# A change to a kernel

A Trainium2 kernel in raw Bass. Each change is traced through the code before it is run; then its result is given, and at the end why.

## The inputs

The reference program's inputs, by name, type and shape:

~~~text
x: float32 [8, 512, 512]
itok_B_0_15: int32 [8]
itok_B_34_63: int32 [8]
fside_Bx16xSxS_0: float32 [8, 16, 512, 512]
itok_B_0_7: int32 [8]
condB_dt: float32 [8]
mask_Bx1xSxS_bk0: bool [8, 1, 512, 512]
L0_cond_down_W: float32 [128, 512]
L0_cond_down_b: float32 [128]
L0_cond_up_W: float32 [512, 128]
L0_cond_up_b: float32 [512]
L0_cond_expert_W: float32 [16, 128, 128]
L0_cond_expert_b: float32 [16, 128]
L0_cond_domain_emb: float32 [16, 128]
L0_cond_ln_gamma: float32 [512]
L0_cond_ln_beta: float32 [512]
L1_cond_W_ada: float32 [512, 1024]
L1_cond_b_ada: float32 [1024]
L1_cond_Wq: float32 [512, 512]
L1_cond_bq: float32 [512]
L1_cond_Wk: float32 [512, 512]
L1_cond_bk: float32 [512]
L1_cond_Wv: float32 [512, 512]
L1_cond_bv: float32 [512]
L1_cond_Wo: float32 [512, 512]
L1_cond_bo: float32 [512]
L1_cond_W1: float32 [512, 2048]
L1_cond_b1: float32 [2048]
L1_cond_W2: float32 [2048, 512]
L1_cond_b2: float32 [512]
L1_cond_g2: float32 [512]
L1_cond_beta2: float32 [512]
L2_cond_Wi: float32 [8, 512, 2048]
L2_cond_bi: float32 [8, 2048]
L2_cond_Wo: float32 [8, 2048, 512]
L2_cond_bo: float32 [8, 512]
L2_cond_gamma: float32 [8, 512]
L2_cond_beta: float32 [8, 512]
L3_cond_A_grid: float32 [2, 512, 512]
L3_cond_B_grid: float32 [3, 512, 512]
~~~

## The kernel

This version passes the check below. Parts that the changes do not touch are left out, as marked.

~~~python
import math
from contextlib import ExitStack
import numpy as np
import concourse.bass as bass
from concourse import mybir
ALU = mybir.AluOpType
ACT = mybir.ActivationFunctionType
F32 = mybir.dt.float32
F16 = mybir.dt.float16
BF16 = mybir.dt.bfloat16
I32 = mybir.dt.int32
U8 = mybir.dt.uint8
LINKS_A = 18
LINKS_B = 134
P = 128
B, S, D = 8, 512, 512
T = S // P
C = D // P
NE0, A = 16, 128
H, HD = 16, 32
G = H // 4
FF = 2048
NF = FF // P
# ... lines 24 to 35 left out
        for key, bank in order:
# ... lines 37 to 41 left out
def rsqrt_steps(dve, link, v, y, a, seed_bits, v_bits, fused=True):
    link(dve.tensor_scalar(seed_bits, v_bits, -0.5, RSQRT_SEED, ALU.mult, ALU.add))
    for _ in range(3):
        link(dve.tensor_tensor(a, y, y, ALU.mult))
        if not fused:
            link(dve.tensor_tensor(a, a, v, ALU.mult))
            link(dve.tensor_scalar(a, a, -0.5, 1.5, ALU.mult, ALU.add))
            link(dve.tensor_tensor(y, a, y, ALU.mult))
            continue
        link(dve.scalar_tensor_tensor(out=a, in0=a, scalar=-0.5, in1=v, op0=ALU.mult, op1=ALU.mult))
        link(dve.scalar_tensor_tensor(out=y, in0=a, scalar=1.5, in1=y, op0=ALU.add, op1=ALU.mult))
# ... lines 53 to 55 left out
NR = 3
def pv_parts(u):
    return [(v, kb) for v in range(NQ // 2) for kb in range(T) if 2 * v + 3 + kb // 2 == u]
BESIDE = {0: [("v", 2), ("xT", 0), ("xT", 1)], 1: [("v", 3), ("xT", 2), ("xT", 3)],
          2: [("down",), ("q", 1)], 3: [("expert",), ("k", 1)], 4: [("up", 0), ("up", 1)],
          5: [("R", 0), ("up", 2), ("up", 3)], 6: [("q", 2)], 7: [("k", 2)], 9: [("R", 1)], 10: [("q", 3)],
          11: [("k", 3)], 13: [("R", 2)], 17: [("R", 3)]}
ACT_AFTER = {0: 3, 1: 3, 3: 2, 5: 0, 6: 3, 9: 0, 10: 3, 13: 0, 17: 0}
DVE_AFTER = {4: 2, 5: 2}
ACT_L0 = {9: (("scale0", 0), ("scale0", 1)), 10: (("scale0", 2), ("scale0", 3)),
# ... lines 66 to 72 stand in the diff
        if u < NQ:
            order += [(("S", u, i), i) for i in range(4)]
        for v, kb in pv_parts(u):
            if v % 2 == 0 and kb == 0:
                order.append((("ctx", v // 2), 7))
        keys = [("T", u - 2, 3)] if 1 < u <= NQ + 1 else []
        keys += BESIDE.get(u, []) + ([("T", u - 1, i) for i in range(3)] if 0 < u <= NQ else [])
        for key in keys:
# ... lines 81 to 83 left out
def attention_pass(nc, a, ada_rows, x2_dram):
    order = [(("q", 0), 4), (("k", 0), 5), (("v", 0), 6), (("v", 1), 7)]
    order += attention_slots()
    order += [(("x1T", c), 4 + c) for c in range(C)]
    order += [(("wo", t), t) for t in range(T)]
    banks = Banks(order, ("ctx",))
    with ExitStack() as ctx:
        def sb(name, shape, dt):
            return ctx.enter_context(nc.sbuf_tensor(name, shape, dt))
        def sem(name):
            return ctx.enter_context(nc.semaphore(name))
        wq, wk, wv, wo = ([sb(f"w{n}_{h}", [P, C, D], F16) for h in ("hi", "lo")] for n in "qkvo")
        wdown = [sb(f"wdown_{h}", [P, C, A], F16) for h in ("hi", "lo")]
        wup = [sb(f"wup_{h}", [P, D], F16) for h in ("hi", "lo")]
        wexp = [sb(f"wexp_{h}", [P, A], F16) for h in ("hi", "lo")]
        ident = sb("ident", [P, P], F32)
        ident_bf = sb("ident_bf", [P, P], BF16)
        down_b = sb("down_b", [P, 1], F32)
        bq, bk, bv = (sb(f"b{n}", [P, C], F32) for n in "qkv")
        up_b, ln_g, ln_b, bo = (sb(n, [P, D], F32) for n in ("up_b", "ln_g", "ln_b", "bo"))
        ada = sb("ada", [P, 2, D], F32)
        dom = sb("dom", [P, B], I32)
# ... lines 106 to 108 left out
        dom_at = sb("dom_at", [1, B], I32)
# ... lines 110 to 113 left out
        xin = sb("xin", [P, T, D], F32)
        x1 = sb("x1", [P, T, D], F32)
        xT = [sb(f"xT_{h}", [P, C, S], F16) for h in ("hi", "lo")]
# ... lines 117 to 124 left out
        tiles = sb("tiles", [P, 4 * NR, S], F32)
        nmax = sb("nmax", [P, 2, 4], F32)
        rsum = sb("rsum", [P, T, H], F32)
        rinv = sb("rinv", [P, T, 4], F32)
        rinv_x = sb("rinv_x", [P, T, P], F32)
        rinv_T = sb("rinv_T", [P, S], F32)
        ctx32 = sb("ctx32", [P, S], F32)
# ... lines 132 to 138 stand in the diff
        steps = sb("steps", [P, B], F32)
        freq = sb("freq", [P, 2], F32)
        ang = sb("ang", [P, C, B], F32)
        turns = sb("turns", [P, C, B], F32)
        emb = sb("emb", [P, C, B], F32)
        w_ada = bias[:, 0:4, :, :].rearrange("p n t s -> p n (t s)")
        b_ada = x1[0:B, 0:2, :].rearrange("p t d -> p (t d)")
        rows = x1[0:B, 2:4, :].rearrange("p t d -> p (t d)")
        stats = sb("stats", [P, T, 6], F32)
        mv = sb("mv", [P, T, 2], F32)
        var = sb("var", [P, T], F32)
        rstd = sb("rstd", [P, T], F32)
        shift = sb("shift", [P, T], F32)
# ... lines 152 to 158 stand in the diff
        ident_set = sem("ident_set")
        weights_split = sem("weights_split")
        x_in = sem("x_in")
        mask_in = sem("mask_in")
        expert_in = sem("expert_in")
        ada_in = sem("ada_in")
        bias_in = [sem(f"bias{i}_in") for i in range(NB)]
# ... lines 166 to 169 left out
        stats_ready = sem("stats_ready")
        first_full = sem("first_tiles_full")
# ... lines 172 to 177 left out
        ada_full = sem("ada_full")
        rows_ready = sem("ada_rows_ready")
# ... lines 180 to 186 left out
        g_split = sem("g_split")
        e_split = sem("e_split")
        v32_ready = sem("v32_ready")
        xb_ready = sem("xb_ready")
# ... lines 191 to 197 stand in the diff
        x1_ready = sem("x1_ready")
        x1b_ready = sem("x1b_ready")
        prob_ready = sem("prob_ready")
        pT_ready = [sem("pT_first_two_ready"), sem("pT_last_two_ready")]
# ... lines 202 to 210 left out
        chain = sem("dve_chain")
        carrier = sem("wait_carrier")
        sp_carrier = sem("sp_wait_carrier")
        block = ctx.enter_context(nc.Block())
        BEGUN = {"vector": (pT_ready[0], ctx_ready, scored, ctx_split),
                 "scalar": (x2_out, prob_ready, pT_ready[1], v32_ready), "tensor": (pv_done,)}
        base = {s: 1 for sems in BEGUN.values() for s in sems}
        base |= {xT_split: C, hid_ready: 2, y_ready: T, x1T_split: C, x2_ready: T}
        def begin(eng, name):
            for s in BEGUN[name]:
                eng.sem_inc(s, 1)
        def read_by(key):
            name, k = key[0], key[-1] if len(key) > 1 else 0
            return {"xT": (xT_split, C, k), "down": (hid_ready, 2, 0), "expert": (hid_ready, 2, 1),
                    "up": (y_ready, T, k), "x1T": (x1T_split, C, k), "q": (q32_ready, C, k),
# ... lines 226 to 228 left out
        def claim(pe, it, key):
# ... lines 230 to 235 left out
            pe.wait_ge(signal, base.get(signal, 0) + it * per + (0 if banks.first[key] else k + 1))
            return psum[bank]
        def arrived(eng, it, key):
            bank, before, _ = banks.place[key]
            eng.wait_ge(full[bank], it * banks.uses[bank] + before + 1)
            return psum[bank]
        def full_of(key):
            return full[banks.place[key][0]]
        FIRST = [("xT", c) for c in range(C)] + [("down",), ("expert",)] + [("up", t) for t in range(T)]
        FIRST += [("x1T", c) for c in range(C)]
        FIRST_BANK = {key: i if i < 6 else i - 6 for i, key in enumerate(FIRST)}
        def before_it(it):
            return 0 if it is None else it + 1
        def l0_tile(eng, it, key):
            if it is None:
                eng.wait_ge(first_full, FIRST.index(key) + 1)
                return psum[FIRST_BANK[key]]
            return arrived(eng, it, key)
        WEIGHTS = [("down_WT", wdown), ("up_WT", wup), ("Wq", wq), ("Wk", wk), ("Wv", wv), ("Wo", wo)]
        VECS = [(down_b[:, :], a["down_b"]), (bq[:, :], a["bq"]), (bk[:, :], a["bk"]), (bv[:, :], a["bv"]),
                (up_b[:, :], a["up_b"].partition_broadcast(P)), (ln_g[:, :], a["ln_g"].partition_broadcast(P)),
                (ln_b[:, :], a["ln_b"].partition_broadcast(P)), (bo[:, :], a["bo"].partition_broadcast(P))]
# ... lines 258 to 265 stand in the diff
            sp.dma_start(steps_i[:, :], a["steps"].partition_broadcast(P)).then_inc(steps_in, 16)
            sp.dma_start(freq[:, :], a["freqs"]).then_inc(steps_in, 16)
            sp.dma_start(dom[:, :], a["dom"].partition_broadcast(P)).then_inc(dom_in, 16)
            def load_x(seq, t):
                sp.dma_start(xin[:, t, :], a["x"][seq, t * P:(t + 1) * P, :]).then_inc(x_in, 16)
# ... lines 271 to 273 left out
                sp.dma_start(exp_vec[:, :], a["exp_vec"][e]).then_inc(expert_in, 16)
            def load_ada(seq):
                sp.dma_start(ada[:, :, :], ada_rows[seq].rearrange("(k d) -> k d", k=2).partition_broadcast(P)).then_inc(ada_in, 16)
            def load_mask(seq):
# ... lines 278 to 308 stand in the diff
                    sp.wait_ge(scored, 1 + it * (T * H) + max(0, 2 * (n - NB) + 2))
                    u, h = n // 2, 4 * (n // 8) + 2 * (n % 2)
                    src = a["bias"][it, h:h + 2, (u % T) * P:(u % T + 1) * P, :].rearrange("h p s -> p h s")
                    sp.dma_start(bias[:, n % NB, :, :], src).then_inc(bias_in[n % NB], 16)
# ... lines 313 to 315 left out
                sp.sem_inc(sp_carrier, 1)
                for t in range(T):
                    sp.wait_ge(x1b_ready, it * T + t + 1)
                    sp.sem_inc(sp_carrier, 1)
                    load_x(nxt, t)
                sp.wait_ge(x1_ready, it * T + T)
# ... lines 322 to 328 left out
        def _(pool):
            pool.memset(ident[:, :], 0.0).then_inc(ident_set, 1)
            pool.wait_ge(ident_set, 1)
            pool.affine_select(out=ident[:, :], in_=ident[:, :], compare_op=ALU.not_equal, fill=1.0, base=0,
                               pattern=[[-1, P]], channel_multiplier=1).then_inc(ident_set, 1)
            pool.wait_ge(ident_set, 2)
            pool.tensor_copy(ident_bf[:, :], ident[:, :]).then_inc(ident_set, 1)
            pool.wait_ge(vec_in, 16 * len(VECS))
            count = [0]
            def pool_link(base, ins):
                count[0] += 1
                ins.then_inc(pool_chain, 1)
                pool.wait_ge(pool_chain, base + count[0])
            def rstd_of_norm(base, q, which):
                def link(ins):
                    pool_link(base, ins)
                    pool.sem_inc(pool_carrier, 1)
                pool.wait_ge(stats_ready, q * (2 * T) + (which + 1) * T)
                pool.sem_inc(pool_carrier, 1)
                link(pool.tensor_scalar(var[:, :], mv[:, :, 1], 1e-5, None, ALU.add))
                rsqrt_steps(pool, link, var[:, :], rstd[:, :], newt[:, :], rstd[:, :].bitcast(I32),
                            var[:, :].bitcast(I32), fused=False)
                link(pool.tensor_scalar(newt[:, :], mv[:, :, 0], -1.0, None, ALU.mult))
                pool.tensor_tensor(shift[:, :], newt[:, :], rstd[:, :], ALU.mult).then_inc(rstd_ready, 1)
            def up_bias(it):
                q = before_it(it)
                pool.wait_ge(x_in, q * 64 + 64)
                l0_tile(pool, it, ("xT", C - 1))
                for t in range(T):
                    pool.tensor_tensor(xin[:, t, :], xin[:, t, :], up_b[:, :], ALU.add).then_inc(xb_ready, 1)
# ... lines 359 to 380 stand in the diff
                count[0] = 0
                for t in range(T):
                    pool.wait_ge(x2_ready, it * T + t + 1)
                    pool.wait_ge(x1_ready, it * T + t + 1)
                    pool.tensor_tensor(x1[:, t, :], xin[:, t, :], bo[:, :], ALU.add).then_inc(x1b_ready, 1)
                pool.wait_ge(mask_ready, it * 1 + 1)
                for u in range(NQ):
# ... lines 388 to 393 left out
                    if u == 10:
                        rstd_of_norm(base, it + 1, 0)
                    if u in (11, 12):
                        gain(it, base, 0, 2 * u - 22)
                        gain(it, base, 0, 2 * u - 21)
                rstd_of_norm(base, it + 1, 1)
                pool.wait_ge(ada_in, it * 16 + 32)
                for t in range(T):
                    gain(it, base, 1, t)
        @block.tensor
        def _(pe):
# ... lines 405 to 410 left out
            def transposes(bank, c):
                for t in range(T):
                    mm = pe.transpose(bank[:, t * P:(t + 1) * P], xin[:, t, c * P:(c + 1) * P], ident[:, :])
                return mm
            def l0_products(it, key):
                q = before_it(it)
                name, i = key[0], key[-1]
                bank = psum[FIRST_BANK[key]] if it is None else claim(pe, it, key)
                if name == "xT":
                    pe.wait_ge(x_in, q * 64 + 64)
                    mm = transposes(bank, i)
                if name == "x1T":
                    pe.wait_ge(x1_ready, q * T + T)
                    mm = transposes(bank, i)
                if name == "down":
                    pe.wait_ge(xT_split, q * C + C)
                    for c in range(C):
                        mm = three(bank[:, :], [w[:, c, :] for w in wdown], [x[:, c, :] for x in xT], c == 0, c == C - 1)
                if name == "expert":
                    pe.wait_ge(expert_ready, q + 1)
                    pe.wait_ge(g_split, q + 1)
                    mm = three(bank[:, :], [w[:, :] for w in wexp], hT, True, True)
                if name == "up":
                    pe.wait_ge(e_split, q + 1)
                    mm = three(bank[:, :], [x[:, i * P:(i + 1) * P] for x in hT], [w[:, :] for w in wup], True, True)
                mm.then_inc(first_full if it is None else full_of(key), 1)
            for key in FIRST[:-C]:
                if key == ("down",):
                    pe.wait_ge(weights_split, 2)
                l0_products(None, key)
            pe.wait_ge(emb_ready, 2)
            pe.wait_ge(w_ada_in, 32)
            for i in range(2):
                for c in range(C):
# ... lines 445 to 457 stand in the diff
                        else:
                            w = [p[:, c, m * P:(m + 1) * P] for p in (wq if name == "q" else wk)]
                            x = [p[:, c, :] for p in x1T]
                        mm = three(bank[:, :], w, x, c == 0, c == C - 1)
                    mm.then_inc(full_of(key), 1)
                def spread(g):
                    bank = claim(pe, it, ("R", g))
                    pe.wait_ge(rinv_ready, it * G + g + 1)
                    for t in range(T):
                        mm = pe.transpose(bank[:, t * P:(t + 1) * P], rinv_x[:, t, :], ident[:, :])
                    mm.then_inc(full_of(("R", g)), 1)
                def scores(u):
# ... lines 470 to 479 left out
                    for i in range(4):
                        rows = slice(HD * i, HD * i + HD)
                        pe.matmul(psum[i][:, :], q32[rows, g, j * P:(j + 1) * P], k32[rows, g, :],
                                  start=i < 2, stop=True).then_inc(full[i], 1)
                def values(v, kb):
# ... lines 485 to 492 left out
                    for i in range(4):
                        h = 4 * g + i
                        mm = pe.matmul(psum[7][HD * i:HD * i + HD, cols], v32[:, kb, h * HD:(h + 1) * HD],
                                       pT[:, v % 2, i, kb, :], start=kb == 0, stop=kb == T - 1)
                    if kb == T - 1:
                        mm.then_inc(pv_done, 1)
                def turn(u, i):
                    pe.wait_ge(prob_ready, 1 + it * HT + 4 * u + i + 1)
                    bank = claim(pe, it, ("T", u, i))
                    for t in range(T):
                        mm = pe.transpose(bank[:, t * P:(t + 1) * P], tiles[:, 4 * (u % NR) + i, t * P:(t + 1) * P],
                                          ident[:, :])
# ... lines 505 to 510 stand in the diff
                        mm = three(psum[t][:, :], [x[:, c, t * P:(t + 1) * P] for x in xT],
                                   [p[:, c, :] for p in wo], c == 0, c == C - 1)
                        if c == C - 1:
                            mm.then_inc(full_of(("wo", t)), 1)
# ... lines 515 to 517 left out
                for u in range(SLOTS_ALL):
# ... lines 519 to 522 left out
                    for key in BESIDE.get(u, []):
# ... lines 524 to 527 left out
                        else:
                            l0_products(it, key)
# ... lines 530 to 539 left out
                for c in range(C):
                    l0_products(it, ("x1T", c))
# ... lines 542 to 544 left out
        def _(act):
            begin(act, "scalar")
            def l0_part(it, key):
                q = before_it(it)
                if key[0] == "xT":
                    bank = l0_tile(act, it, key)
                    act.activation(xT[0][:, key[1], :], bank[:, :], ACT.Copy).then_inc(x_hi, 1)
                if key[0] == "x1T":
                    bank = l0_tile(act, it, key)
                    act.activation(x1T[0][:, key[1], :], bank[:, :], ACT.Copy).then_inc(x1_hi, 1)
                if key[0] == "down":
                    bank = l0_tile(act, it, key)
                    act.activation(hid32[:, :], bank[:, :], ACT.Gelu, scale=1.0 / WS, bias=down_b[:, :])\
                        .then_inc(hid_ready, 1)
                if key[0] == "expert":
                    act.wait_ge(expert_ready, q + 1)
                    act.wait_ge(g_split, q + 1)
                    bank = l0_tile(act, it, key)
                    act.activation(hid32[:, :], bank[:, :], ACT.Identity, scale=1.0 / WS, bias=exp_bias[:, :])\
                        .then_inc(hid_ready, 1)
                if key[0] in ("scale0", "scale1"):
                    which, t = int(key[0] == "scale1"), key[1]
                    act.wait_ge(rstd_ready, q * 2 + which + 1)
                    act.activation(xin[:, t, :], xin[:, t, :], ACT.Identity, scale=rstd[:, t:t + 1],
# ... lines 569 to 575 stand in the diff
            act.wait_ge(emb_ready, 1)
# ... lines 577 to 594 stand in the diff
                def take(key):
                    name, m = key[0], key[-1]
                    if name == "q":
                        bank = arrived(act, it, key)
                        act.activation(q32[:, m, :], bank[:, :], ACT.Identity, scale=1.0 / (WS * math.sqrt(HD)),
                                       bias=bq[:, m:m + 1]).then_inc(q32_ready, 1)
# ... lines 601 to 608 left out
                    elif name in ("xT", "down", "expert"):
                        l0_part(it, key)
# ... lines 611 to 616 left out
                def evacuate(u, i):
                    bank = arrived(act, it, ("T", u, i))
                    act.wait_ge(pv_done, 1 + it * (NQ // 2) + max(0, u // 2 - 1))
                    act.activation(pT[:, (u // 2) % 2, i, :, (u % 2) * P:(u % 2 + 1) * P],
                                   bank[:, :].rearrange("p (t q) -> p t q", t=T), ACT.Copy).then_inc(pT_ready[1], 1)
                for u in range(SLOTS_ALL):
                    if 1 < u <= NQ + 1:
                        evacuate(u - 2, 3)
                    for i in range(5):
# ... lines 626 to 628 left out
                        if i < 4 and u < NQ:
                            tile = tiles[:, 4 * (u % NR) + i, :]
# ... lines 631 to 636 left out
                    for part in ACT_L0.get(u, ()):
                        l0_part(it, part)
# ... lines 639 to 641 left out
                for c in range(2):
                    l0_part(it, ("x1T", c))
                context_hi(G - 1)
                for c in range(2, C):
                    l0_part(it, ("x1T", c))
# ... lines 647 to 651 left out
        def _(dve):
            links = [0]
            def chained(base):
                def link(ins):
                    links[0] += 1
                    ins.then_inc(chain, 1)
                    dve.wait_ge(chain, base + links[0])
                return link
            begin(dve, "vector")
            dve.sem_inc(x2_ready, T)
# ... lines 662 to 669 left out
            link(dve.tensor_scalar(k, k, MAGIC, None, ALU.subtract))
            for part in TWO_PI:
                link(dve.scalar_tensor_tensor(out=lo, in0=k, scalar=-part, in1=lo, op0=ALU.mult, op1=ALU.add))
            hi, over = ang[:, 2:4, :], turns[:, 2:4, :]
            link(dve.tensor_scalar(hi, lo, math.pi / 2, None, ALU.add))
            link(dve.tensor_scalar(over, hi, math.pi, -2.0 * math.pi, ALU.is_gt, ALU.mult))
            link(dve.tensor_tensor(hi, hi, over, ALU.add))
# ... lines 677 to 685 left out
            def weight_lo(i):
                hi, lo = WEIGHTS[i][1]
                dve.wait_ge(weights_hi, i + 1)
                dve.scalar_tensor_tensor(out=weight_view(lo), in0=raw_view(i, hi), scalar=WS, in1=weight_view(hi),
                                         op0=ALU.mult, op1=ALU.subtract).then_inc(weights_split, 1)
            def l0_part(link, it, part):
                q = before_it(it)
                name, i = part[0], part[-1]
                col = slice(0, 1) if it is None else bass.ds((it + 1) % B, 1)
                if name == "expert_weights":
                    dve.wait_ge(expert_in, q * 32 + 32)
                    link(dve.tensor_scalar(exp_eff[:, :], exp_raw[:, :], valid[:, col], None, ALU.mult))
                    link(dve.scalar_tensor_tensor(out=exp_eff[:, :], in0=ident[:, :], scalar=invalid[:, col],
                                                  in1=exp_eff[:, :], op0=ALU.mult, op1=ALU.add))
                    link(dve.tensor_scalar(wexp[0][:, :], exp_eff[:, :], WS, None, ALU.mult))
                    link(dve.scalar_tensor_tensor(out=wexp[1][:, :], in0=exp_eff[:, :], scalar=WS, in1=wexp[0][:, :],
                                                  op0=ALU.mult, op1=ALU.subtract))
                    dve.scalar_tensor_tensor(out=exp_bias[:, :], in0=exp_vec[:, 0:1], scalar=valid[:, col],
                                             in1=exp_vec[:, 1:2], op0=ALU.mult, op1=ALU.add).then_inc(expert_ready, 1)
                if name == "xT":
                    bank = psum[FIRST_BANK[part] if it is None else banks.place[part][0]]
                    dve.wait_ge(x_hi, q * C + i + 1)
                    dve.tensor_tensor(xT[1][:, i, :], bank[:, :], xT[0][:, i, :], ALU.subtract).then_inc(xT_split, 1)
                if name in ("g", "e"):
                    dve.wait_ge(hid_ready, q * 2 + (1 if name == "g" else 2))
                    link(dve.tensor_copy(hT[0], hid32[:, :]))
                    dve.tensor_tensor(hT[1], hid32[:, :], hT[0], ALU.subtract)\
                        .then_inc(g_split if name == "g" else e_split, 1)
                if name == "y":
                    bank = l0_tile(dve, it, ("up", i))
                    dve.wait_ge(xb_ready, q * T + i + 1)
                    dve.scalar_tensor_tensor(out=xin[:, i, :], in0=bank[:, :], scalar=1.0 / WS, in1=xin[:, i, :],
                                             op0=ALU.mult, op1=ALU.add).then_inc(y_ready, 1)
                if name in ("stats0", "stats1"):
                    dve.wait_ge(y_ready if name == "stats0" else ln0_ready, q * T + i + 1)
                    link(dve.bn_stats(stats[:, i, :], xin[:, i, :]))
                    dve.sem_inc(carrier, 1)
                    dve.bn_aggr(mv[:, i, :], stats[:, i, :]).then_inc(stats_ready, 1)
                if name == "x1T":
                    bank = psum[FIRST_BANK[part] if it is None else banks.place[part][0]]
# ... lines 726 to 761 stand in the diff
                link = chained(it * LINKS_A + before)
                dve.wait_ge(mask_in, it * 16 + 16)
                dve.tensor_scalar(mask_add[:, :, :], mask_raw[:, :, :], NEG, None, ALU.mult).then_inc(mask_ready, 1)
                def take(key):
# ... lines 766 to 770 left out
                    part = {"xT": ("xT", m), "down": ("g",), "expert": ("e",), "up": ("y", m)}.get(name)
                    if part:
                        l0_part(link, it, part)
                def context(g):
# ... lines 775 to 777 left out
                    dve.tensor_tensor(ctx32[:, :], psum[7][:, :], rinv_T[:, :], ALU.mult).then_inc(ctx_ready, 1)
                def context_lo(g):
                    dve.wait_ge(ctx_hi, it * G + g + 1)
                    dve.wait_ge(ctx_ready, 1 + it * G + g + 1)
                    dve.scalar_tensor_tensor(out=xT[1][:, g, :], in0=ctx32[:, :], scalar=bv[:, g:g + 1],
                                             in1=xT[0][:, g, :], op0=ALU.add, op1=ALU.subtract)\
                        .then_inc(ctx_split, 1)
                take(("k", 0))
                for u in range(SLOTS_ALL):
                    if u == 1:
                        dve.wait_ge(x2_out, 1 + it * 64)
                    for i in range(5):
# ... lines 790 to 793 left out
                        if i < 4 and u < NQ:
# ... lines 795 to 800 left out
                            dve.sem_inc(carrier, 1)
                            dve.tensor_tensor_reduce(tiles[:, 4 * (u % NR) + i, :], bank[:, :], bias[:, half % NB, i % 2, :],
                                                     -1.0, 3.0e38, ALU.add, ALU.min, nmax[:, u % 2, i:i + 1])\
                                .then_inc(scored, 1)
                    for g in range(G):
                        if u == 4 * g + 4:
                            dve.wait_ge(prob_ready, 1 + it * HT + 16 * (g + 1))
                            link(dve.reciprocal(rinv[:, :, :], rsum[:, :, 4 * g:4 * g + 4]))
                            dve.tensor_copy(rinv_x[:, :, :].rearrange("p t (i d) -> p t i d", d=HD),
                                            rinv[:, :, :].unsqueeze(3).to_broadcast([P, T, 4, HD]))\
                                .then_inc(rinv_ready, 1)
                    if 0 < u <= NQ:
                        for i in (0, 1):
# ... lines 814 to 816 left out
                            dve.tensor_copy(pT[:, v % 2, i, :, ((u - 1) % 2) * P:((u - 1) % 2 + 1) * P],
# ... lines 818 to 845 left out
def ffn_pass(nc, a, x2_dram, out):
# ... lines 847 to 862 left out
    with ExitStack() as ctx:
        def sb(name, shape, dt):
            return ctx.enter_context(nc.sbuf_tensor(name, shape, dt))
        def sem(name):
            return ctx.enter_context(nc.semaphore(name))
        w1 = [sb(f"w1_{h}", [P, C, FF], F16) for h in ("hi", "lo")]
        w2 = [sb(f"w2_{h}", [P, NF, D], F16) for h in ("hi", "lo")]
        wl = [sb(f"wl_{h}", [P, NW, 2 * D], F16) for h in ("hi", "lo")]
        raw = sb("raw2", [P, 2, 2 * D], F32)
        ident = sb("ident2", [P, P], F32)
# ... lines 873 to 883 left out
        xT = [sb(f"x3T_{h}", [P, C, S], F16) for h in ("hi", "lo")]
        g32 = sb("g32", [P, 2, S], F32)
        gT = [sb(f"g2T_{h}", [P, 4, S], F16) for h in ("hi", "lo")]
# ... lines 887 to 891 left out
        vsp = [sb(f"vsp_{h}", [P, T, D], F16) for h in ("hi", "lo")]
        msp = [sb(f"msp_{h}", [P, T, D], F16) for h in ("hi", "lo")]
# ... lines 894 to 896 left out
        mv = sb("mv2", [P, T, 2], F32)
        var = sb("var2", [P, T], F32)
        rstd = sb("rstd2", [P, T], F32)
        newt = sb("newt2", [P, T], F32)
        psum = [ctx.enter_context(nc.psum_tensor(f"ffn_bank{i}", [P, S], F32)) for i in range(8)]
        full = [sem(f"ffn_bank{i}_full") for i in range(8)]
        vec_in = sem("ffn_vec_in")
# ... lines 904 to 907 left out
        w_raw_in = [sem(f"w_raw{i}_in") for i in range(6)]
# ... lines 909 to 914 left out
        chunk_in = [sem(f"chunk{i}_in") for i in range(2)]
# ... lines 916 to 920 left out
        first_full = sem("first_h2T_full")
# ... lines 922 to 946 left out
        carrier = sem("ffn_wait_carrier")
        block = ctx.enter_context(nc.Block())
        BEGUN = {"vector": (sum_ready, chunk_split, y_done, r_ready, g_split),
                 "gpsimd": (beta_prod,), "scalar": (gelu_ready, out_ready, *out_stored)}
        base = {s: 1 for sems in BEGUN.values() for s in sems}
        base[h2T_split] = C
        def begin(eng, name):
            for s in BEGUN[name]:
                eng.sem_inc(s, 1)
        def claim(pe, it, key):
# ... lines 957 to 960 left out
            pe.wait_ge(signal, base.get(signal, 0) + it * per + (0 if banks.first[key] else k + 1))
# ... lines 962 to 978 left out
        for k in range(0, NF, 2):
            src = a["W2"][k * P:(k + 2) * P, :].rearrange("(k p) n -> p k n", p=P)
            PIECES.append((src, w2[0][:, k:k + 2, :], w2[1][:, k:k + 2, :]))
        RAWS = [raw[:, 0, :], raw[:, 1, :]]
        RAWS += [v.rearrange("p k d -> p (k d)") for v in (prod[:, 0:2, :], prod[:, 2:4, :], tmp[:, :, :], outt[:, :, :])]
        NR = len(RAWS)
# ... lines 985 to 989 left out
        def stencil_load(sp, it, kind, t):
            rows = slice(t * P, (t + 1) * P)
            if kind == "alpha":
# ... lines 993 to 996 left out
                for i, g in enumerate((0, 2, 4)):
                    sp.dma_start(grid[:, i, :], a["grids"][g, rows, :]).then_inc(alpha_in, 16)
            else:
# ... lines 1000 to 1006 left out
                for i, g in enumerate((1, 3)):
                    sp.dma_start(into[:, i, :], a["grids"][g, rows, :]).then_inc(beta_in, 16)
        @block.sync
        def _(sp):
            sp.dma_start(idx[:, :], a["idx2"].rearrange("(o b) -> o b", o=1)).then_inc(idx_in, 16)
            sp.dma_start(x2n[:, :, :], x2_dram[0].rearrange("(t p) d -> p t d", p=P)).then_inc(x2_in, 16)
            for dst, src in COLS:
                sp.dma_start(dst, src).then_inc(vec_in, 16)
            sp.dma_start(dmat[:, :, :], a["dmat"]).then_inc(dmat_in, 16)
            sp.dma_start(halo_w[:, :], a["halo"]).then_inc(dmat_in, 16)
            for i, (src, _, _) in enumerate(PIECES):
                if i >= NR:
                    sp.wait_ge(w_split, i - NR + 1)
                sp.dma_start(piece_raw(i), src).then_inc(w_raw_in[i % NR], 16)
            sp.wait_ge(w_split, len(PIECES))
            sp.wait_ge(idx_clipped, 1)
            with sp.Fori(0, B) as it:
                e = sp.value_load(idx[0:1, bass.ds(it, 1)], min_val=0, max_val=NE2 - 1)
                def load_chunk(k):
                    sp.wait_ge(chunk_split, 1 + it * NF + max(0, k - 1))
                    sp.dma_start(raw[:, k % 2, :], a["W_l2"][e, k]).then_inc(chunk_in[k % 2], 16)
# ... lines 1028 to 1035 left out
                def load_halo():
                    sp.wait_ge(alpha_done, it * T + T)
                    sp.wait_ge(zeroed, 3)
                    for k, part in enumerate((*vsp, *msp)):
                        sp.dma_start(halo[k:k + 1, 1:T, :], part[P - 1:P, 0:T - 1, :]).then_inc(halo_in, 16)
                        sp.dma_start(halo[4 + k:5 + k, 0:T - 1, :], part[0:1, 1:T, :]).then_inc(halo_in, 16)
# ... lines 1042 to 1065 left out
        def beta_products(pool, it, t):
# ... lines 1067 to 1076 left out
            pool.tensor_tensor(into[:, 2, :], into[:, 1, :], into[:, 0, :], ALU.subtract).then_inc(beta_prod, 1)
# ... lines 1078 to 1081 left out
        def _(pool):
            begin(pool, "gpsimd")
            pool.memset(ident[:, :], 0.0).then_inc(ident_set, 1)
# ... lines 1085 to 1090 left out
            pool.wait_ge(vec_in, 16 * len(COLS))
# ... lines 1092 to 1118 left out
        def stencil(pe, bank, t, rows_beside):
# ... lines 1120 to 1127 left out
            for i, (w, x) in enumerate(terms):
                mm = pe.matmul(bank[:, :], w, x, start=(i == 0), stop=(i == len(terms) - 1))
            return mm
        @block.tensor
        def _(pe):
# ... lines 1133 to 1139 left out
            def h2_transposes(bank, c):
                for t in range(T):
                    mm = pe.transpose(bank[:, t * P:(t + 1) * P], h2[:, t, c * P:(c + 1) * P], ident[:, :])
                return mm
            pe.wait_ge(h2_ready, T)
            for c in range(C):
                h2_transposes(psum[c], c).then_inc(first_full, 1)
            with pe.Fori(0, B) as it:
                def up(n):
# ... lines 1149 to 1152 left out
                    for c in range(C):
# ... lines 1154 to 1160 left out
                        mm = three(bank[:, :], w, [x[:, c, :] for x in xT], c == 0, c == C - 1)
                    mm.then_inc(full_of(("up", n)), 1)
                def down(n):
# ... lines 1164 to 1168 left out
                    for t in range(T):
                        if n == 0 and t == 0:
                            pe.wait_ge(r_ready, 1 + it * T)
                        mm = three(psum[t][:, :], [x[:, n % 4, t * P:(t + 1) * P] for x in gT], w, k == 0, k == NF - 1)
                        if k == NF - 1:
                            mm.then_inc(acc_full, 1)
                    if k < NF - 1:
                        mm.then_inc(down_done, 1)
# ... lines 1177 to 1181 left out
                for half in range(2):
                    if half:
                        run_stencil(0)
                        for t in range(T):
                            pe.wait_ge(x3_ready, it * T + T)
                            for c in range(C):
                                mm = pe.transpose(psum[c][:, t * P:(t + 1) * P], x2[:, t, c * P:(c + 1) * P], ident[:, :])
                                if t == T - 1:
                                    mm.then_inc(full_of(("x3T", c)), 1)
# ... lines 1191 to 1204 left out
            for t in range(T):
                pe.wait_ge(alpha_done, B * T + min(T, t + 2))
                stencil(pe, psum[t], t, False).then_inc(full[t], 1)
# ... lines 1208 to 1219 left out
        def _(act):
            begin(act, "scalar")
            act.wait_ge(vec_in, 16 * len(COLS))
            for i, (_, hi, _) in enumerate(PIECES):
                if i == 2 * C:
                    for c in range(C):
                        act.wait_ge(first_full, c + 1)
                        act.activation(xT[0][:, c, :], psum[c][:, :], ACT.Copy).then_inc(hi_done, 1)
                act.wait_ge(w_raw_in[i % NR], 16 * (i // NR + 1))
                act.activation(hi, piece_raw(i), ACT.Copy, scale=WS).then_inc(w_hi, 1)
# ... lines 1230 to 1265 left out
        def _(dve):
# ... lines 1267 to 1270 left out
            def chained(base):
                def link(ins):
                    mark(ins)
                    dve.wait_ge(chain, base + links[0])
                return link
            def norm_stats(link, src, tiles):
# ... lines 1277 to 1279 left out
                dve.sem_inc(carrier, 1)
# ... lines 1281 to 1287 left out
            def norm_scale(link, dst, src, gain, tiles, signal):
# ... lines 1289 to 1292 left out
                for t in tiles:
                    dve.tensor_tensor(dst[:, t, :], dst[:, t, :], gain, ALU.mult).then_inc(signal, 1)
# ... lines 1295 to 1301 left out
            def alpha(link, it, t):
# ... lines 1303 to 1317 left out
                dve.tensor_tensor(vsp[1][:, t, :], w, vsp[0][:, t, :], ALU.subtract).then_inc(alpha_done, 1)
            def y_part(it, t):
                return x2[:, t, :] if after_loop(it) else tmp[:, 0, :]
            def beta(link, it, t):
                dve.wait_ge(beta_prod, 1 + it * 16 + 4 * t + 4)
                dve.wait_ge(alpha_done, it * T + (t + 1 if after_loop(it) else T))
                pa, pb, less, plus = ((h2 if after_loop(it) else prod)[:, i, :] for i in range(4))
# ... lines 1325 to 1338 left out
                dve.tensor_tensor(s[:, D - 1:D], sbb[:, 1:2], sa[:, 1:2], ALU.subtract).then_inc(y_done, 1)
# ... lines 1340 to 1356 left out
            dve.wait_ge(vec_in, 16 * len(COLS))
# ... lines 1358 to 1361 left out
            for i, (_, hi, lo) in enumerate(PIECES):
# ... lines 1363 to 1368 left out
                dve.scalar_tensor_tensor(out=lo, in0=piece_raw(i), scalar=WS, in1=hi,
                                         op0=ALU.mult, op1=ALU.subtract).then_inc(w_split, 1)
# ... lines 1371 to 1435 left out
def four_layers(nc, a, out):
    ada_rows = nc.dram_tensor("ada_rows", (B, 2 * D), F32).ap()
    x2 = nc.dram_tensor("x2_rows", (B, S, D), F32).ap()
# ... lines 1439 to 1494 left out
~~~

## The check

Each version is built for the chip and then run in the instruction-level simulator with its race detector on. The run must end, and the outputs must be finite and agree with the reference within bounds. A version can fail by a data race, a semaphore race, a deadlock, NaN or inf, wrong values, a read of memory that it has not written, or a refusal by the build. The simulator fills memory that was never written with NaN and refuses most reads of bytes that still belong to an earlier tile.

## Change 1, to the kernel above

~~~diff
--- before.py
+++ after.py
@@ -66,7 +66,6 @@
           14: tuple(("scale1", t) for t in range(T))}
 DVE_L0 = {1: (("expert_weights",),), 6: (("stats0", 0), ("stats0", 1)), 7: (("stats0", 2), ("stats0", 3)),
           11: (("stats1", 0), ("stats1", 1)), 12: (("stats1", 2), ("stats1", 3))}
-PROLOGUE_DVE = [("g",), ("e",)] + [(name, t) for name in ("y", "stats0", "stats1") for t in range(T)]
 def attention_slots():
     order, ring = [], 0
     for u in range(SLOTS_ALL):
@@ -132,7 +131,9 @@
         pT = sb("pT", [P, 2, 4, T, 2 * P], F32)
         hid32 = rinv_T
         hT = [ctx32[:, h * D // 2:(h + 1) * D // 2].bitcast(F16) for h in range(2)]
-        raw = tiles[:, 0:8, :].rearrange("p (w t) s -> p w t s", w=2)
+        RAWS = [tiles[:, 8, :], tiles[:, 9, :]]
+        RAWS += [tiles[:, 4 * i:4 * i + 4, :].rearrange("p t s -> p (t s)") for i in range(2)]
+        RAWS += [pT[:, 0, 2 * i:2 * i + 2, :, :].rearrange("p i t q -> p (i t q)") for i in range(2)]
         x1T = [sb(f"x1T_{h}", [P, C, S], F16) for h in ("hi", "lo")]
         x2t = tiles[:, 4:8, :]
         steps_i = sb("steps_i", [P, B], I32)
@@ -152,7 +153,7 @@
         newt = sb("newt", [P, T], F32)
         psum = [ctx.enter_context(nc.psum_tensor(f"bank{i}", [P, S], F32)) for i in range(8)]
         full = [sem(f"bank{i}_full") for i in range(8)]
-        raw_in = [sem(f"raw{i}_in") for i in range(2)]
+        raw_in = [sem(f"raw{i}_in") for i in range(6)]
         vec_in = sem("vec_in")
         dom_in = sem("dom_in")
         dom_clipped = sem("dom_clipped")
@@ -191,7 +192,6 @@
         y_ready = sem("y_ready")
         scored = sem("scored")
         rstd_ready = sem("rstd_ready")
-        gained = sem("gained")
         scaled0 = sem("scaled0")
         ln0_ready = sem("ln0_ready")
         scaled1 = sem("scaled1")
@@ -258,8 +258,7 @@
         def weight_view(tile):
             return tile[:, :, :] if len(tile.shape) == 3 else tile[:, :]
         def raw_view(i, tile):
-            n = tile.shape[-1] * (tile.shape[1] if len(tile.shape) == 3 else 1)
-            v = raw[:, i % 2, :, :].rearrange("p t s -> p (t s)")[:, 0:n]
+            v = RAWS[i]
             return v.rearrange("p (c n) -> p c n", c=tile.shape[1]) if len(tile.shape) == 3 else v
         @block.sync
         def _(sp):
@@ -278,31 +277,31 @@
                 sp.dma_start(mask_raw[:, :, :], a["mask"][seq].rearrange("(t p) s -> p t s", p=P)).then_inc(mask_in, 16)
             def load_weight(i):
                 name, (hi, _) = WEIGHTS[i]
-                if i >= 2:
-                    sp.wait_ge(weights_split, i - 1)
                 src = a[name]
                 if len(hi.shape) == 3 and name != "down_WT":
                     src = src.rearrange("(c p) n -> p c n", p=P)
-                sp.dma_start(raw_view(i, hi), src).then_inc(raw_in[i % 2], 16)
+                sp.dma_start(raw_view(i, hi), src).then_inc(raw_in[i], 16)
             for t in range(T):
                 load_x(0, t)
             load_weight(0)
             load_weight(1)
+            for dst, src in VECS[:5]:
+                sp.dma_start(dst, src).then_inc(vec_in, 16)
+            load_weight(2)
             sp.wait_ge(dom_clipped, 1)
             load_expert(slice(0, 1))
-            for dst, src in VECS:
+            for dst, src in VECS[5:]:
                 sp.dma_start(dst, src).then_inc(vec_in, 16)
+            load_weight(3)
             sp.dma_start(w_ada, a["W_ada"].rearrange("(c p) n -> p c n", p=P)).then_inc(w_ada_in, 16)
             sp.dma_start(b_ada, a["b_ada"].partition_broadcast(B)).then_inc(w_ada_in, 16)
+            load_weight(4)
             load_mask(0)
-            load_weight(2)
-            load_weight(3)
+            load_weight(5)
             sp.wait_ge(rows_ready, 3)
             sp.dma_start(ada_rows, rows).then_inc(rows_out, 16)
             sp.wait_ge(rows_out, 16)
             load_ada(0)
-            load_weight(4)
-            load_weight(5)
             with sp.Fori(0, B) as it:
                 nxt = (it + 1) % B
                 def load_bias(n):
@@ -359,22 +358,12 @@
             def gain(it, base, which, t):
                 q = before_it(it)
                 times, plus = ((ln_g[:, :], ln_b[:, :]), (ada[:, 0, :], ada[:, 1, :]))[which]
-                if it is None:
-                    pool.wait_ge(gained, which * T + t + 1)
-                else:
-                    pool.wait_ge((scaled0, scaled1)[which], q * T + t + 1)
-                    pool_link(base, pool.tensor_tensor(xin[:, t, :], xin[:, t, :], times, ALU.mult))
+                pool.wait_ge((scaled0, scaled1)[which], q * T + t + 1)
+                pool_link(base, pool.tensor_tensor(xin[:, t, :], xin[:, t, :], times, ALU.mult))
                 pool.tensor_tensor(xin[:, t, :], xin[:, t, :], plus, ALU.add).then_inc((ln0_ready, x1_ready)[which], 1)
             up_bias(None)
-            rstd_of_norm(0, 0, 0)
-            for t in range(T):
-                gain(None, 0, 0, t)
-            rstd_of_norm(0, 0, 1)
-            pool.wait_ge(ada_in, 16)
-            for t in range(T):
-                gain(None, 0, 1, t)
             before_loop = count[0]
-            POOL_LINKS = before_loop + 2 * T
+            POOL_LINKS = 2 * 15 + 2 * T
             pool.wait_ge(rows_out, 16)
             with pool.Fori(0, B) as it:
                 base = before_loop + it * POOL_LINKS
@@ -445,13 +434,20 @@
                     mm = pe.matmul(psum[6 + i][0:B, :], emb[:, c, :], w_ada[:, c, i * D:(i + 1) * D],
                                    start=(c == 0), stop=(c == C - 1))
                 mm.then_inc(ada_full, 1)
-            for key in FIRST[-C:]:
-                l0_products(None, key)
-            pe.wait_ge(weights_split, len(WEIGHTS))
+            for t in range(T):
+                pe.wait_ge(x1_ready, t + 1)
+                for c in range(C):
+                    mm = pe.transpose(psum[FIRST_BANK[("x1T", c)]][:, t * P:(t + 1) * P], xin[:, t, c * P:(c + 1) * P],
+                                      ident[:, :])
+                    if t == T - 1:
+                        mm.then_inc(first_full, 1)
+            pe.wait_ge(weights_split, 4)
             with pe.Fori(0, B) as it:
                 def project(key):
                     name, m = key
                     bank = claim(pe, it, key)
+                    if name == "v" and m == 0:
+                        pe.wait_ge(weights_split, 5)
                     for c in range(C):
                         if name == "v":
                             w, x = [p[:, c, m * P:(m + 1) * P] for p in x1T], [p[:, c, :] for p in wv]
@@ -505,6 +501,8 @@
                     mm.then_inc(full_of(("T", u, i)), 1)
                 def out_products(c):
                     pe.wait_ge(ctx_split, 1 + it * G + c + 1)
+                    if c == 0:
+                        pe.wait_ge(weights_split, len(WEIGHTS))
                     for t in range(T):
                         if c == 0:
                             claim(pe, it, ("wo", t))
@@ -569,7 +567,7 @@
                                    bias=shift[:, t:t + 1]).then_inc(scaled1 if which else scaled0, 1)
             def weight_hi(i):
                 hi = WEIGHTS[i][1][0]
-                act.wait_ge(raw_in[i % 2], 16 * (i // 2 + 1))
+                act.wait_ge(raw_in[i], 16)
                 act.activation(weight_view(hi), raw_view(i, hi), ACT.Copy, scale=WS).then_inc(weights_hi, 1)
             act.wait_ge(angles_reduced, 1)
             act.activation(ang[:, :, :], ang[:, :, :], ACT.Sin).then_inc(emb_ready, 1)
@@ -577,18 +575,15 @@
             act.activation(emb[:, :, :], ang[:, :, :], ACT.Silu).then_inc(emb_ready, 1)
             weight_hi(0)
             weight_hi(1)
-            act.wait_ge(vec_in, 16 * len(VECS))
-            for key in FIRST[:C + 2]:
+            for key in FIRST[:C]:
                 l0_part(None, key)
             weight_hi(2)
+            act.wait_ge(vec_in, 16 * len(VECS))
+            l0_part(None, ("down",))
             weight_hi(3)
-            for t in range(T):
-                l0_part(None, ("scale0", t))
-            for t in range(T):
-                l0_part(None, ("scale1", t))
+            l0_part(None, ("expert",))
             weight_hi(4)
             weight_hi(5)
-            act.wait_ge(weights_split, len(WEIGHTS))
             for c in range(C):
                 l0_part(None, ("x1T", c))
             with act.Fori(0, B) as it:
@@ -726,36 +721,54 @@
                     dve.wait_ge(x1_hi, q * C + i + 1)
                     dve.tensor_tensor(x1T[1][:, i, :], bank[:, :], x1T[0][:, i, :], ALU.subtract).then_inc(x1T_split, 1)
             dve.wait_ge(ident_set, 2)
-            dve.wait_ge(vec_in, 16 * len(VECS))
             for i in range(2):
                 weight_lo(i)
-            link(dve.tensor_scalar(bq[:, :], bq[:, :], 1.0 / math.sqrt(HD), None, ALU.mult))
-            todo = list(range(2, len(WEIGHTS)))
-            l0_part(link, None, ("expert_weights",))
             for c in range(C):
                 l0_part(link, None, ("xT", c))
-            for part in PROLOGUE_DVE:
-                l0_part(link, None, part)
-                if part == ("stats0", T - 1):
-                    for i in range(2):
-                        dve.wait_ge(ada_full, i + 1)
-                        dve.tensor_tensor(rows[:, i * D:(i + 1) * D], psum[6 + i][0:B, :], b_ada[:, i * D:(i + 1) * D],
-                                          ALU.add).then_inc(rows_ready, 1)
-                    dve.wait_ge(rows_ready, 2)
-                    dve.tensor_scalar(rows[:, 0:D], rows[:, 0:D], 1.0, None, ALU.add).then_inc(rows_ready, 1)
-                if part in (("stats0", T - 1), ("stats1", T - 1)):
-                    which = int(part[0] == "stats1")
-                    weight_lo(todo.pop(0))
-                    if which:
-                        dve.wait_ge(ada_in, 16)
-                    for t in range(T):
-                        dve.wait_ge((scaled0, scaled1)[which], t + 1)
-                        dve.tensor_tensor(xin[:, t, :], xin[:, t, :], (ln_g[:, :], ada[:, 0, :])[which], ALU.mult)\
-                            .then_inc(gained, 1)
-            while todo:
-                weight_lo(todo.pop(0))
+            l0_part(link, None, ("expert_weights",))
+            weight_lo(2)
+            dve.wait_ge(vec_in, 16 * len(VECS))
+            link(dve.tensor_scalar(bq[:, :], bq[:, :], 1.0 / math.sqrt(HD), None, ALU.mult))
+            l0_part(link, None, ("g",))
+            weight_lo(3)
+            l0_part(link, None, ("e",))
+            for name in ("y", "stats0"):
+                for t in range(T):
+                    l0_part(link, None, (name, t))
+            def rstd_first(which):
+                dve.wait_ge(stats_ready, which * T + T)
+                dve.sem_inc(carrier, 1)
+                link(dve.tensor_scalar(var[:, :], mv[:, :, 1], 1e-5, None, ALU.add))
+                rsqrt_steps(dve, link, var[:, :], rstd[:, :], newt[:, :], rstd[:, :].bitcast(I32), var[:, :].bitcast(I32))
+                dve.sem_inc(rstd_ready, 1)
+            def norm_first(which, t):
+                times, plus = ((ln_g[:, :], ln_b[:, :]), (ada[:, 0, :], ada[:, 1, :]))[which]
+                link(dve.scalar_tensor_tensor(out=xin[:, t, :], in0=xin[:, t, :], scalar=mv[:, t, 0:1], in1=times,
+                                              op0=ALU.subtract, op1=ALU.mult))
+                dve.sem_inc((scaled0, scaled1)[which], 1)
+                dve.scalar_tensor_tensor(out=xin[:, t, :], in0=xin[:, t, :], scalar=rstd[:, t:t + 1], in1=plus,
+                                         op0=ALU.mult, op1=ALU.add).then_inc((ln0_ready, x1_ready)[which], 1)
+            rstd_first(0)
+            for t in range(2):
+                norm_first(0, t)
+            for i in range(2):
+                dve.wait_ge(ada_full, i + 1)
+                dve.tensor_tensor(rows[:, i * D:(i + 1) * D], psum[6 + i][0:B, :], b_ada[:, i * D:(i + 1) * D],
+                                  ALU.add).then_inc(rows_ready, 1)
+            dve.wait_ge(rows_ready, 2)
+            dve.tensor_scalar(rows[:, 0:D], rows[:, 0:D], 1.0, None, ALU.add).then_inc(rows_ready, 1)
+            for t in range(2, T):
+                norm_first(0, t)
+            for t in range(T):
+                l0_part(link, None, ("stats1", t))
+            rstd_first(1)
+            dve.wait_ge(ada_in, 16)
+            for t in range(T):
+                norm_first(1, t)
             for c in range(C):
                 l0_part(link, None, ("x1T", c))
+            weight_lo(4)
+            weight_lo(5)
             before = links[0]
             with dve.Fori(0, B) as it:
                 links[0] = 0
~~~

### Trace

1. Hunks in order.
 - `PROLOGUE_DVE` goes.
 - `raw` (tiles slots 0-7, two halves) becomes `RAWS`: tiles slots 8, 9, 0-3, 4-7 and two halves of `pT[:, 0]`. `raw_in` grows from 2 to 6 semaphores and `gained` goes.
 - `raw_view` indexes `RAWS`. SP drops its wait on `weights_split` and interleaves weights with vectors.
 - Pool drops its prologue norms; `POOL_LINKS = 2 * 15 + 2 * T`.
 - PE makes the first x1T tiles with t outermost, waits `weights_split` 4, then 5 at v0 and 6 at the first out product.
 - ACT drops the prologue scales and its wait on all six weights.
 - DVE gets `rstd_first` and `norm_first`, moves its `vec_in` wait, and does weights 4 and 5 last.

2. Shapes of `RAWS`. wdown is [P, 4, 128], 512 values, and `tiles[:, 8, :]` has 512. wup has 512, and slot 9 has 512. wq and wk have 4*512 = 2048; four slots give 2048. For wv and wo, `pT[:, 0, 2*i:2*i+2, :, :]` is 2*4*256 = 2048 contiguous values. `tiles` has 4*3 = 12 slots, so 8 and 9 exist. The six regions are disjoint, so loads need no recycling wait. Three extra semaphores net are small growth, and no SBUF tensor is added.

3. Can the loop overwrite a raw region before its readers end? ACT reads it in `weight_hi(i)`; DVE reads it in `weight_lo(i)` after `dve.wait_ge(weights_hi, i + 1)`. The loop's first writer of `tiles` is DVE's `tensor_tensor_reduce`, after all six `weight_lo` in DVE's queue; the raws in `tiles` are those of `weight_lo` 0 to 3, and the `link` wait of the `e` part after `weight_lo(3)` covers these reads. ACT's `evacuate` into `pT[:, 0, 3]` at u=2 needs a T bank, whose PE transposes wait on `prob_ready`, downstream of DVE score work issued after `weight_lo(5)`. DVE's own `pT` copies also come later, and wait for a T bank in the same way. The removed ACT wait on `weights_split` is covered by this path.

4. Weight readers. PE waits 4 before the loop: down, up, q, k. v0 has `pe.wait_ge(weights_split, 5)` after its claim; the order list starts q0, k0, v0, v1, so later v parts follow. Wo is read only in `out_products`, and c=0 waits 6. `weights_split` rises in the order 0..5, because DVE calls 0, 1, 2, 3, 4, 5. Does PE see x1T complete at it=0? Bank 4 was last held by x1T in the cycle; its base is C = 4, so q0 waits `x1T_split` 4, after the prologue's four increments. That closes.

5. Prologue cycle check.
 - PE waits `weights_split` 2; SP loads 0 and 1 without waiting, ACT does hi 0, 1 and DVE lo 0, 1. Then xT goes from PE to ACT to DVE.
 - ACT does hi 2, then waits `vec_in` 128; SP issues 5 + 3 vectors, with only `dom_clipped` between.
 - DVE: expert weights (`expert_in` 32), lo 2 (`weights_hi` 3), `vec_in`, g (`hid_ready` 1 from ACT down), lo 3 (ACT hi 3 follows down), e.
 - ACT expert waits `expert_ready` and `g_split`, both issued by DVE earlier than lo 3. No edge points back.
 - PE up, then the ada products; DVE waits `ada_full` after two `norm_first`. SP then sees `rows_ready` 3, writes rows, loads ada; DVE waits `ada_in` 16. SP's six weight loads all precede that wait. `weight_hi(4)` and `(5)` need only those loads. DVE's x1T parts need `x1_hi`, from ACT after hi 5; lo 4 and 5 need hi 4 and 5, already issued. No cycle.

6. Vectors before their wait. Between its old and new place for `vec_in`, DVE runs lo 0, 1, 2, xT and expert weights, reading raw, the hi weights, psum, `xT[0]`, ident, exp_raw, exp_eff, `wexp[0]`, valid, invalid and exp_vec, none of them in `VECS`. `bq` scaling is after the wait. ACT's xT copies use no vector; `down_b` comes after its wait. Pool still waits for all.

7. `rstd_first` and `norm_first`. `rstd_first(0)` waits `stats_ready` 4, so mv is complete. Each op that feeds the next is in `link`: one tensor_scalar, seed, three rounds of three. `a = y*y*-0.5*v`, `y = (a + 1.5)*y` is Newton's step. `norm_first`: (x - mean)*times, linked, then *rstd + plus. This equals the former scale and shift followed by gain. Operands are fp32 SBUF from partition 0 with [P, 1] pointer scalars, and for the fused adds no PSUM is involved.

8. Hazards around it. stats1 for t waits `ln0_ready` t+1, so xin is written; t=3 waits 4, after the last read of rstd by norm 0, so `rstd_first(1)` may rewrite rstd. mv's first-norm reads were linked. norm 1 reads ada after `ada_in` 16 and `+1.0` has already been stored in rows. Is an op on xin concurrent with Pool? Pool's `up_bias` finished it: y waits `xb_ready`. Pool's next access waits `x1_ready`. Closed.

9. Semaphores with a new incrementer. Prologue DVE gives `rstd_ready` 2, `scaled0/1` 4 each, `ln0_ready` 4, `x1_ready` 4, the same totals as before. Loop increments: Pool's `rstd_ready` waits `stats_ready` 12 from DVE's loop; ACT's scale waits `rstd_ready` 3; Pool's gain waits `scaled0` 5. Pool's `x1_ready` increments follow its wait for 4. So no loop increment can precede the DVE ones, and no wait can be met by the wrong one.

10. Pool count. `before_loop` is now 0, with no link before the loop. A norm is 1 + 1 + 3*4 + 1 = 15 links; two norms and eight gains give 38 = `POOL_LINKS`. The old value was 30 + 8, so it agrees. DVE's loop has 4 expert + 2 g/e + 8 stats + 4 reciprocals = 18 = `LINKS_A`, and `before` is measured after the new prologue links.

11. PE x1T tiles. Banks 4, 5, 6, 7 by `FIRST_BANK` (10-6 .. 13-6). Their older users are down and expert (ACT read, before `e_split`) and the ada products in 6, 7 (DVE read, before `rows_ready`). PE waits `x1_ready` 1, which follows rows, so no bank collides. Each t writes its own 128 columns; transposes do not build on each other, so cleared bits do no harm. At t=3 four increments take `first_full` from 10 to 14 in c order; ACT waits 11..14, so it reads bank 4 while PE is on another bank.

12. `x1` aliases. Pool's x1 write follows `rows_out` 16 and `x1_ready`, both after b_ada and rows are read. SP's wait at `x1_ready, it * T + T` now covers DVE's ada reads, since the second op on each tile increments it and the first is linked before. The lines between SP's bias load and its x loads are left out, but that part is unchanged.

13. Nothing found fails. The riskiest new access is the raw Wo in `pT[:, 0, 2:4]`, which ACT's first `evacuate` overwrites without a direct wait; DVE's program order with `scored` and `prob_ready` closes it. The forecast is a pass, with some doubt left to lines not printed.

Verdict before the run: it passes the check (chance of passing: 83 in 100).

### Result

The version passed the check. It also gave the right result on a Trainium2 chip.

## Why change 1 passed

A near version failed with a data race:

~~~text
RaceCondition: Single-core race (core 0)
READ(mv) without proper synchronization with prior op WRITE(mv) which is DVE instruction #49, but this READ is only synchronized with DVE instructions through #48.
Prior Instruction I-2922 : DVE BNStatsAggregate out=[dt.float32@mv_set+6:[[8, 128], [1, 2]]] in=[dt.float32@stats_set+18:[[24, 128], [1, 6]]]  update:S[stats_ready]++1
[cut]
~~~

From that version to this one:

~~~diff
--- before.py
+++ after.py
@@ -364,5 +364,5 @@
             up_bias(None)
             before_loop = count[0]
-            POOL_LINKS = before_loop + 2 * T
+            POOL_LINKS = 2 * 15 + 2 * T
             pool.wait_ge(rows_out, 16)
             with pool.Fori(0, B) as it:
@@ -736,5 +736,7 @@
                 for t in range(T):
                     l0_part(link, None, (name, t))
-            def rstd_first():
+            def rstd_first(which):
+                dve.wait_ge(stats_ready, which * T + T)
+                dve.sem_inc(carrier, 1)
                 link(dve.tensor_scalar(var[:, :], mv[:, :, 1], 1e-5, None, ALU.add))
                 rsqrt_steps(dve, link, var[:, :], rstd[:, :], newt[:, :], rstd[:, :].bitcast(I32), var[:, :].bitcast(I32))
@@ -747,5 +749,5 @@
                 dve.scalar_tensor_tensor(out=xin[:, t, :], in0=xin[:, t, :], scalar=rstd[:, t:t + 1], in1=plus,
                                          op0=ALU.mult, op1=ALU.add).then_inc((ln0_ready, x1_ready)[which], 1)
-            rstd_first()
+            rstd_first(0)
             for t in range(2):
                 norm_first(0, t)
@@ -760,5 +762,5 @@
             for t in range(T):
                 l0_part(link, None, ("stats1", t))
-            rstd_first()
+            rstd_first(1)
             dve.wait_ge(ada_in, 16)
             for t in range(T):
~~~

The easiest place to break was the new DVE norm. The last op of a stats part is `dve.bn_aggr(mv[:, i, :], stats[:, i, :]).then_inc(stats_ready, 1)`; it is not passed through `link`, so nothing in that part waits for it. Before the change Pool read `mv`, behind its own `stats_ready` wait. Now DVE reads `mv[:, :, 1]` right after. The line that keeps this right is `dve.wait_ge(stats_ready, which * T + T)`, 4 for the first norm and 8 for the second, with a `sem_inc(carrier, 1)` after it.

The near version's `rstd_first()` lacked both lines. Its message names the write as `BNStatsAggregate` into `mv_set+6`, tile 3 of `mv`, updating `stats_ready`; the read was covered only through DVE #48, one short of #49. The reader is not named in the printed part; it is likely the `tensor_scalar` on `mv[:, :, 1]`. The rule comes from the message, and the Trainium skill's VectorE page agrees: the drain between DVE ops does not make a same-engine read-after-write safe.

The near version also had `POOL_LINKS = before_loop + 2 * T`, which is 0 + 8, against 38 links per trip. Its message does not reach that fault; what it would do was not run.

The trace in hindsight. The forecast was right. Step 7 decided it: "`rstd_first(0)` waits `stats_ready` 4, so mv is complete"; step 10 closed the other repaired line with 15 links per norm and 38 in all, which recounts.

Step 8 holds in "t=3 waits 4, after the last read of rstd by norm 0": before the loop only DVE increments `ln0_ready`, and it reaches 4 when the second op of `norm_first(0, 3)`, norm 0's last read of rstd, has completed. Step 10's "4 expert + 2 g/e + 8 stats + 4 reciprocals" gives 18 and rests partly on left-out lines, as do step 3's T-bank path and step 5's `dom_clipped`. The pass settles step 13's doubt for this build.

To carry over. When work moves from Pool to DVE, check that a wait or an explicit drain on DVE covers its own last unlinked write (here `bn_aggr` into `mv`) before reading it, and that link totals derived from the removed prologue are restated.
